# A change to a kernel

A Trainium2 kernel in Tile for eight cores. Each change is traced through the code before it is run; then its result is given, and at the end why.

## The inputs

From the reference program:

~~~python
kernel_name = 'mk_adaln_d1_jaxref_r8_c8486a'
~~~

The reference program's inputs, by name, type and shape, before any split over the cores:

~~~text
L0_attn_x: bfloat16 [8, 256, 128]
L0_attn_Wq: bfloat16 [128, 128]
L0_attn_bq: bfloat16 [128]
L0_attn_Wk: bfloat16 [128, 128]
L0_attn_bk: bfloat16 [128]
L0_attn_Wv: bfloat16 [128, 128]
L0_attn_bv: bfloat16 [128]
L0_attn_Wo: bfloat16 [128, 128]
L0_attn_bo: bfloat16 [128]
L0_ffn_Wr: bfloat16 [128, 8]
L0_ffn_br: bfloat16 [8]
L0_ffn_W1: bfloat16 [8, 128, 512]
L0_ffn_b1: bfloat16 [8, 512]
L0_ffn_g1: bfloat16 [8, 512]
L0_ffn_be1: bfloat16 [8, 512]
L0_ffn_W2: bfloat16 [8, 512, 128]
L0_ffn_b2: bfloat16 [8, 128]
L0_ffn_g2: bfloat16 [8, 128]
L0_ffn_be2: bfloat16 [8, 128]
L0_c: bfloat16 [8, 128]
L0_wmod: bfloat16 [128, 768]
~~~

## The kernel

This version passes the check below. Lines that stand in the diff are not repeated here, as marked.

~~~python
# ... lines 1 to 3 stand in the diff
F32 = mybir.dt.float32
BF = mybir.dt.bfloat16
FP16 = mybir.dt.float16
AF = mybir.ActivationFunctionType
OP = mybir.AluOpType
AX = mybir.AxisListType
EPS = 1e-5
E = 8
def input_shard_spec():
    ax = ("core_a", "core_b", "hbm")
    return {"L0_attn_x": (ax, None, None), "L0_c": (ax, None)}
def _tables():
    t = np.arange(256)
    f = np.arange(128)
    ang = 2 * np.pi * np.outer(t, f) / 256.0
    cf = np.zeros((256, 256), np.float64)
    cf[:, :128] = np.cos(ang)
    cf[:, 128:] = -np.sin(ang)
    cf[:, 128] = np.cos(np.pi * t)
    cf = cf.reshape(128, 512)
    ga, gb, gs = np.cos(ang).T.copy(), np.cos(ang).T.copy(), np.sin(ang).T.copy()
    ga[0] = 0.5
    gb[0] = 0.5 * np.cos(np.pi * t)
    g = np.concatenate([ga, gs, -gs, gb], axis=1)
    hi = np.arange(128)
# ... lines 29 to 56 stand in the diff
            for j in range(2):
                cc.wait_inc(cc.sems[j], 16, acquire=[every[j][:]])
# ... lines 59 to 71 stand in the diff
    Y.dma_start(out=wmod[:], in_=I["wmod"][:, :])
    wqk = cp.tile([128, 256], BF, name="wqk")
    Y.dma_start(out=wqk[:, 0:128], in_=I["attn_Wq"][:, :])
    Y.dma_start(out=wqk[:, 128:256], in_=I["attn_Wk"][:, :])
    brow = cp.tile([1, 3, 128], BF, name="brow")
    for i, k in enumerate(("attn_bq", "attn_bk")):
        P_.dma_start(out=brow[:, i, :], in_=I[k][None, :])
# ... lines 79 to 84 stand in the diff
    wvo = cp.tile([128, 256], BF, name="wvo")
    Y.dma_start(out=wvo[:, 0:128], in_=I["attn_Wv"][:, :])
    g1r = cp.tile([E, 512], BF, name="g1r")
    Y.dma_start(out=g1r[:], in_=I["ffn_g1"][:, :])
    w2 = cp.tile([128, E, 4, 128], BF, name="w2")
# ... lines 90 to 96 stand in the diff
    brr = cp.tile([1, E], BF, name="brr")
    rows2 = cp.tile([E, 3, 128], BF, name="rows2")
    def ldw(h, which):
        es = slice(4 * h, 4 * h + 4)
        if which == 2:
            Y.dma_start(out=w2[:, es, :, :], in_=I["ffn_W2"][es].rearrange("e (p c) d -> p e c d", c=4))
        else:
            Y.dma_start(out=w1[:, es, :], in_=I["ffn_W1"][es].rearrange("e d f -> d e f"))
# ... lines 105 to 111 stand in the diff
    Y.dma_start(out=wr[:], in_=I["ffn_Wr"][:, :])
    Y.dma_start(out=brr[:], in_=I["ffn_br"][None, :])
    ldw(1, 2)
    Y.dma_start(out=brow[:, 2, :], in_=I["attn_bo"][None, :])
    ldw(1, 1)
    for i, k in enumerate(("ffn_b2", "ffn_g2", "ffn_be2")):
        Y.dma_start(out=rows2[:, i, :], in_=I[k][:, :])
    ones = cp.tile([128, 128], BF, name="ones")
    V.memset(ones[:], 1.0)
    epst = cp.tile([128, 1], F32, name="epst")
    V.memset(epst[:], EPS)
    e0 = cp.tile([1, 128], BF, name="e0")
    V.memset(e0[:], 0.0)
# ... lines 125 to 130 stand in the diff
        t = rp.tile([128, 16], F32, name="lnv")
        tv = t[:, 0:var.free_size()]
        S.activation(tv, var, AF.Ln, bias=epst[:])
# ... lines 134 to 140 stand in the diff
            mm_(t[:], ones[:], ones[:], start=True, stop=True)
    with tc.psum_pool(name="psA", bufs=1) as pa:
        warm(30, pa, "w")
        xn = wp.tile([128, 2, 128], FP16, name="xn")
        st = wp.tile([128, 2, 6], F32, name="st")
        mv = wp.tile([128, 2, 2], F32, name="mv")
        rs = wp.tile([128, 2], F32, name="rs")
        for j in range(2):
            V.bn_stats(st[:, j, :], x[:, j, :])
        for j in range(2):
            V.bn_aggr(mv[:, j, :], st[:, j, :])
        rstd(rs[:], mv[:, :, 1])
        ex = wp.tile([128, 1], F32, name="ex")
        S.activation(ex[:], ccol[:], AF.Exp, scale=-1.0)
        for j in range(2):
            V.tensor_scalar(xn[:, j, :], x[:, j, :], mv[:, j, 0:1], rs[:, j:j + 1], OP.subtract, OP.mult)
        V.tensor_scalar_add(ex[:], ex[:], 1.0)
        V.reciprocal(ex[:], ex[:])
        sil = wp.tile([128, 1], BF, name="sil")
        V.tensor_mul(sil[:], ex[:], ccol[:])
        ph = pa.tile([128, 256], F32, name="ph")
        for j in range(2):
            mm_(ph[:], xn[:, j, :], cft[:, j, :], start=j == 0, stop=j == 1)
        pm = pa.tile([128, 6], F32, name="pm")
        for i, s in enumerate((1, 0, 3, 4, 2, 5)):
# ... lines 166 to 181 stand in the diff
        S.copy(ks[:], pq[:, :, 128:256])
        P = wp.tile([128, 4, 128], BF, name="P")
        for a in range(2):
            V.tensor_tensor(P[:, 2 * a:2 * a + 2, :], pq[:, a, None, 0:128].broadcast_to([128, 2, 128]), ks[:], OP.mult)
# ... lines 186 to 226 stand in the diff
    cb1 = wp.tile([128, 1], F32, name="cb1")
    P_.tensor_scalar(cb1[:], cb, 1.0, None, OP.add)
    wb = wp.tile([128, 1], F32, name="wb")
    P_.tensor_tensor(wb[:], sb, cb1[:], OP.subtract)
    P_.tensor_scalar(wb[:], wb[:], 1.0 / 128, None, OP.mult)
    gr, gp, gn = mcol[:, 4:6], wp.tile([128, 2], F32, name="gp"), wp.tile([128, 2], F32, name="gn")
    ge = wp.tile([128, 2], F32, name="ge")
    P_.tensor_scalar(gp[:], gr, 0.25, None, OP.max)
    P_.tensor_scalar(gn[:], gr, -0.25, None, OP.min)
    P_.tensor_scalar(ge[:], gr, 0.0, None, OP.is_ge)
# ... lines 237 to 250 stand in the diff
    for j in range(2):
        mm_(p8[:], xn[:, j, :], rep[j], start=j == 0, stop=j == 1)
    h8 = wp.tile([128, 128], BF, name="h8")
    S.activation(h8[:], p8[:], AF.Identity, scale=ca1[:], bias=sa)
    pt = pB.tile([128, 2, 4, E], F32, name="pt", tag="pt")
    for i, t in enumerate((g1r, be1r)):
        for c in range(4):
            mm_(pt[:, i, c, :], t[:, c:512:4], eyeb[0:E, 0:E], start=True, stop=True)
    pgb = pB.tile([128, 2, 128], F32, name="pgb", tag="pgb")
    pv = pB.tile([128, 128], F32, name="pv", tag="pv")
    bT = wp.tile([128, 2, 4, E], F32, name="bT")
    S.copy(bT[:, 0], pt[:, 0])
    mm_(pv[:], wvo[:, 0:128], h8[:], start=True, stop=True)
    for i in range(2):
        mm_(pgb[:, i, :], ones[:], dgg[:, i, :], start=True, stop=True)
    gab = wp.tile([128, 2, 128], F32, name="gab")
# ... lines 267 to 274 stand in the diff
    bog = wp.tile([1, 128], BF, name="bog")
    g2r = wp.tile([E, 2, 128], BF, name="g2r")
    wrx = cp.tile([128, E], F32, name="wrx")
    wrc = cp.tile([128, E], F32, name="wrc")
    wrf = cp.tile([128, E], F32, name="wrf")
    brf = cp.tile([1, E], F32, name="brf")
    brB = cp.tile([128, E], F32, name="brB")
    Cm = cp.tile([128, 128], F32, name="Cm")
    sbB = cp.tile([128, 128], F32, name="sbB")
    crow = wp.tile([E, 128], BF, name="crow")
    ssum = wp.tile([128, 1], F32, name="ssum")
    scr = wp.tile([128, 256], FP16, name="scr")
    rsum = wp.tile([128, 1], F32, name="rsum")
# ... lines 288 to 359 stand in the diff
        xT = pd.tile([128, 2, 128], F32, name="xT", tag="A", bufs=2)
        for j in range(2):
            mm_(x1T[:, j, :], x[:, j, :], eyeb[:], start=j == 0, stop=False, skip_group_check=True)
            mm_(x1T[:, j, :], bog[:], ones[0:1, :], start=False, stop=False, skip_group_check=True)
        for j in range(2):
            mm_(xT[:, j, :], ones[0:1, :], ones[0:1, :], start=j == 0, stop=False, skip_group_check=True)
        for j in range(2):
            mm_(px[:, j, :], ws[:, j:256:2], M[:], start=False, stop=False, skip_group_check=True)
        for j in range(2):
            mm_(x1T[:, j, :], M[:], ws[:, j:256:2], start=False, stop=j == 1, skip_group_check=True)
        warm(24, pd, "A", 2)
        st2 = wp.tile([128, 2, 6], F32, name="st2")
        mv2 = wp.tile([128, 2, 2], F32, name="mv2")
        rs2 = wp.tile([128, 2], F32, name="rs2")
        xh = wp.tile([128, 2, 128], FP16, name="xh")
        for j in range(2):
            V.bn_stats(st2[:, j, :], px[:, j, :])
        for j in range(2):
            V.bn_aggr(mv2[:, j, :], st2[:, j, :])
        x1f = wp.tile([128, 2, 128], F32, name="x1f")
        S.copy(x1f[:], x1T[:])
        rstd(rs2[:], mv2[:, :, 1])
        h2T = wp.tile([128, 2, 128], BF, name="h2T")
        for j in range(2):
            V.tensor_scalar(xh[:, j, :], px[:, j, :], mv2[:, j, 0:1], rs2[:, j:j + 1], OP.subtract, OP.mult)
            mm_(xT[:, j, :], xh[:, j, :], eyeh, start=False, stop=j == 1, skip_group_check=True)
        S.copy(h2T[:, 0, :], xT[:, 0, :])
        V.tensor_copy(h2T[:, 1, :], xT[:, 1, :])
# ... lines 388 to 394 stand in the diff
        lgt = wp.tile([128, 2, 2], F32, name="lgt")
        gt = wp.tile([128, 2, 2], F32, name="gt")
        gm = wp.tile([128, 2, E], BF, name="gm")
        gm1 = wp.tile([128, 2, E], F32, name="gm1")
        gm2 = wp.tile([128, 2, E], F32, name="gm2")
        mT = wp.tile([E, 4, 128], BF, name="mT")
        gT = wp.tile([E, 2, 128], BF, name="gT")
        g2s = wp.tile([128, 4, 128], BF, name="g2s")
        box = {}
        def pl_():
            box["pl"] = pl = pd.tile([128, 2, E], F32, name="pl", tag="Z")
            for j in range(2):
                mm_(pl[:, j, :], x1f[:, j, :], wrf[:], start=True, stop=True)
        vq, aq = [], []
        def vtiny(n=1):
            for _ in range(n):
                if vq:
                    vq.pop(0)()
        for j in range(2):
            vq.append(lambda j=j: V.scalar_tensor_tensor(lg[:, j, :], box["pl"][:, j, :], rs2[:, j:j + 1], brB[:], OP.mult, OP.add))
        for j in range(2):
            vq.append(lambda j=j: V.max(top[:, j, :], lg[:, j, :]))
        vq.append(lambda: V.tensor_sub(dl[:], top[:, :, 1], top[:, :, 0]))
# ... lines 418 to 423 stand in the diff
            S.activation(lgt[:, 0, :], l1[:], AF.Copy, scale=-1.0)
        def gates2():
            S.activation(gt[:].rearrange("p k j -> p (k j)"), lgt[:].rearrange("p k j -> p (k j)"), AF.Exp)
        def gates3():
            P_.tensor_tensor(gm1[:], m[:, 0], gt[:, 0, :, None].broadcast_to([128, 2, E]), OP.mult)
            P_.tensor_tensor(gm2[:], m[:, 1], gt[:, 1, :, None].broadcast_to([128, 2, E]), OP.mult)
            P_.tensor_tensor(gm[:], gm1[:], gm2[:], OP.add)
        def masksT():
# ... lines 432 to 438 stand in the diff
            for i in range(4):
                mm_(psel[:, i, :], mT[:, i, :], g2r[:, 0, :], start=True, stop=True)
            S.copy(g2s[:], psel[:])
        def gatesT():
            pgT = pd.tile([E, 2, 128], F32, name="pgT", tag="Z")
            for j in range(2):
                mm_(pgT[:, j, :], gm[:, j, :], eyeb[:], start=True, stop=True)
            S.copy(gT[:], pgT[:])
        def zstart():
# ... lines 448 to 586 stand in the diff
        z = wp.tile([128, 2, 2, 128], BF, name="z")
        sz = wp.tile([128, 2, 2, 6], F32, name="sz")
        mz = wp.tile([128, 2, 2, 2], F32, name="mz")
        lz = wp.tile([128, 2, 2], F32, name="lz")
        rz = wp.tile([128, 2, 2], F32, name="rz")
        w = wp.tile([128, 2, 2, 128], BF, name="wz")
        acc = wp.tile([128, 2, 128], F32, name="acc")
        for j in range(2):
            S.activation(z[:, j], Zv[:, :, j, :], AF.Relu)
        def stats(j):
            for k in range(2):
                V.bn_stats(sz[:, j, k, :], z[:, j, k, :])
            for k in range(2):
                V.bn_aggr(mz[:, j, k, :], sz[:, j, k, :])
        def rzs(j):
            S.activation(lz[:, j], mz[:, j, :, 1], AF.Ln, bias=epst[:])
            for k in range(2):
                S.activation(rz[:, j, k:k + 1], lz[:, j, k:k + 1], AF.Exp, scale=-0.5, bias=lgt[:, k, j:j + 1])
        def ws_(j):
            for k in range(2):
                V.scalar_tensor_tensor(w[:, j, k, :], z[:, j, k, :], mz[:, j, k, 0:1], g2v[:, k, j, :], OP.subtract, OP.mult)
        def fin(j):
            V.scalar_tensor_tensor(acc[:, j, :], w[:, j, 0, :], rz[:, j, 0:1], px[:, j, :], OP.mult, OP.add)
            V.scalar_tensor_tensor(mine[j][:], w[:, j, 1, :], rz[:, j, 1:2], acc[:, j, :], OP.mult, OP.add)
        stats(0)
        rzs(0)
        ws_(0)
        stats(1)
        rzs(1)
        fin(0)
        ws_(1)
        fin(1)
    pg_.__exit__(None, None, None)
~~~

## The check

Each version is built for the chip and then run in the instruction-level simulator with its race detector on. The run must end, and the outputs must be finite and agree with the reference within bounds. A version can fail by a data race, a semaphore race, a deadlock, NaN or inf, wrong values, a read of memory that it has not written, or a refusal by the build. The simulator fills memory that was never written with NaN and refuses most reads of bytes that still belong to an earlier tile. Tile gives a tile its slot at its first write; tiles of one tag take their slots in the order in which the code first writes them, while other ready work may be reordered; a deadlock over slots is found when the kernel is built. The race detector takes semaphore waits and drains, with what follows from them, as order. Queue order serves between TensorE's matmuls and transposes, except in the row-tile case below; on another engine it does not order a compute instruction's write after an earlier compute instruction's read, whatever the distance. It also counts as data races, when nothing orders them, two engines on one PSUM bank and 32-partition quadrant, reads included; two matmuls from different row tiles of one tiling mode into one bank and quadrant; and two Pool instructions in which different Q7 cores both read or both write the same 16 partitions, the cores being counted from each operand's start partition. A wait on an engine's compute instruction covers its earlier compute instructions. Most reads of SBUF or PSUM bytes last written under another tensor's name are refused, padding included.

## Change 1, to the kernel above

~~~diff
--- before.py
+++ after.py
@@ -1,3 +1,4 @@
+import ml_dtypes
 import numpy as np
 import concourse.bass as bass
 from concourse import mybir
@@ -29,28 +30,30 @@
     rep = [(2 * hi[:, None] + j == (hi % 8)[None, :]) for j in range(2)]
     mask = (hi // 8)[:, None] == (hi // 8)[None, :]
     c1 = cf.astype(np.float16)
-    c2 = g.astype(np.float16)
+    c2 = (g / 128).astype(np.float16)
     sel = np.zeros((128, 8, 128))
     for e in range(8):
         sel[e, e, :] = 1.0 / 128
+    bf = ml_dtypes.bfloat16
     c3 = np.concatenate([rep[0], rep[1], mask, np.eye(128)], axis=1).astype(np.float16)
-    return c1, c2, c3, sel[:8].reshape(8, 1024).astype(np.float16)
+    return c1, c2, c3, sel[:8].reshape(8, 1024).astype(bf), np.eye(128).astype(bf)
 def kernel(tc, ins, outs):
     nc = tc.nc
     I = {k.replace("L0_", ""): v for k, v in ins.items()}
     out = outs[0]
-    c1np, c2np, c3np, selnp = _tables()
+    c1np, c2np, c3np, selnp, eyenp = _tables()
     c1d = nc.inline_tensor(c1np, name="tab_dft")
     c2d = nc.inline_tensor(c2np, name="tab_idft")
     c3d = nc.inline_tensor(c3np, name="tab_sel")
     c4d = nc.inline_tensor(selnp, name="tab_row")
+    c5d = nc.inline_tensor(eyenp, name="tab_eye")
     nc.scalar.preload_act_table_set("natural_log_exp_and_others")
     with tc.sbuf_pool(name="const", bufs=1) as cp, tc.sbuf_pool(name="work", bufs=1) as wp, \
             tc.sbuf_pool(name="rot", bufs=3) as rp, tc.sbuf_pool(name="ex", bufs=1) as xp:
         mine = [xp.tile([128, 128], BF, name=f"mine{j}") for j in range(2)]
         every = [xp.tile([128, 8, 128], BF, name=f"every{j}") for j in range(2)]
         with tc.manual_schedule():
-            _body(tc, nc, I, c1d, c2d, c3d, c4d, cp, wp, rp, mine)
+            _body(tc, nc, I, c1d, c2d, c3d, c4d, c5d, cp, wp, rp, mine)
         with tc.collective(replica_groups=[list(range(8))], shared_outs=[every[0][:], every[1][:]], sems=2) as cc:
             for j in range(2):
                 cc.remote_dma_broadcast_einops(every[j][:], mine[j][:], remote_sem=cc.sems[j], repeat="R p f -> S p R f")
@@ -59,13 +62,13 @@
         ov = out[:, :, :].rearrange("r (p j) d -> p r j d", j=2)
         for j in range(2):
             nc.sync.dma_start(out=ov[:, :, j, :], in_=every[j][:])
-def _body(tc, nc, I, c1d, c2d, c3d, c4d, cp, wp, rp, mine):
+def _body(tc, nc, I, c1d, c2d, c3d, c4d, c5d, cp, wp, rp, mine):
     V, S, P_, T, Y = nc.vector, nc.scalar, nc.gpsimd, nc.tensor, nc.sync
     mm_ = T.matmul
     x = cp.tile([128, 2, 128], BF, name="x")
     Y.dma_start(out=x[:], in_=I["attn_x"][0].rearrange("(p j) d -> p j d", p=128))
     ccol = cp.tile([128, 1], BF, name="ccol")
-    P_.dma_start(out=ccol[:], in_=I["c"][0:1, :].rearrange("o k -> k o"))
+    Y.dma_start(out=ccol[:], in_=I["c"][0:1, :].rearrange("o k -> k o"))
     wmod = cp.tile([128, 768], BF, name="wmod")
     cft = cp.tile([128, 2, 256], FP16, name="cft")
     Y.dma_start(out=cft[:], in_=c1d[:, :].rearrange("p (j k) -> p j k", j=2))
@@ -79,6 +82,8 @@
     G = cp.tile([128, 4, 256], FP16, name="G")
     Y.dma_start(out=G[:], in_=c2d[:, :].rearrange("p (i t) -> p i t", i=4))
     c3 = cp.tile([128, 512], FP16, name="c3")
+    eyeb = cp.tile([128, 128], BF, name="eyeb")
+    Y.dma_start(out=eyeb[:], in_=c5d[:, :])
     Y.dma_start(out=c3[:], in_=c3d[:, :])
     rep = [c3[:, 0:128], c3[:, 128:256]]
     mask, eyeh = c3[:, 256:384], c3[:, 384:512]
@@ -90,7 +95,6 @@
     w1 = cp.tile([128, E, 512], BF, name="w1")
     be1r = cp.tile([E, 512], BF, name="be1r")
     b1r = cp.tile([E, 512], BF, name="b1r")
-    selt = cp.tile([E, E, 128], FP16, name="selt")
     selb = cp.tile([E, E, 128], BF, name="selb")
     bvc = cp.tile([128, 1], BF, name="bvc")
     wr = cp.tile([128, E], BF, name="wr")
@@ -105,7 +109,7 @@
     ldw(0, 2)
     Y.dma_start(out=be1r[:], in_=I["ffn_be1"][:, :])
     Y.dma_start(out=b1r[:], in_=I["ffn_b1"][:, :])
-    Y.dma_start(out=selt[:], in_=c4d[:, :].rearrange("e (a b) -> e a b", a=E))
+    Y.dma_start(out=selb[:], in_=c4d[:, :].rearrange("e (a b) -> e a b", a=E))
     Y.dma_start(out=wvo[:, 128:256], in_=I["attn_Wo"][:, :])
     ldw(0, 1)
     Y.dma_start(out=bvc[:], in_=I["attn_bv"][:, None])
@@ -125,6 +129,8 @@
     V.memset(e0[:, 0:1], 256.0)
     osc = cp.tile([128, 128], BF, name="osc")
     V.memset(osc[:], 1.0 / 512)
+    saT = cp.tile([128, 128], BF, name="saT")
+    V.memset(saT[:], 0.0)
     onesf = cp.tile([1, 128], F32, name="onesf")
     V.memset(onesf[:], 1.0)
     def rstd(dst, var, p=-0.5):
@@ -134,7 +140,9 @@
         S.activation(dst, tv, AF.Exp, scale=p)
     pg_ = tc.psum_pool(name="psG", bufs=1)
     pG = pg_.__enter__()
-    px = pG.tile([128, 2, 128], F32, name="px")
+    pxs = pG.tile([128, 512], F32, name="pxs")
+    px = pxs[:, 0:256].rearrange("p (j d) -> p j d", j=2)
+    ps2 = pxs[:, 256:272].rearrange("p (e j) -> p e j", e=E)
     def warm(n, pool, tag, bufs=1):
         t = pool.tile([128, 128], F32, name="warm", tag=tag, bufs=bufs)
         for _ in range(n):
@@ -166,16 +174,15 @@
             mm_(pm[:, i:i + 1], wmod[:, s * 128:(s + 1) * 128], sil[:], start=True, stop=True)
         ca1 = wp.tile([128, 1], F32, name="ca1")
         V.tensor_scalar_add(ca1[:], pm[:, 0:1], 1.0)
-        sa256 = wp.tile([128, 1], F32, name="sa256")
-        V.tensor_scalar(sa256[:], pm[:, 1:2], 256.0, None, OP.mult)
+        V.tensor_scalar(saT[:, 0:1], pm[:, 1:2], 256.0, None, OP.mult)
         hf = wp.tile([128, 256], FP16, name="hf")
-        S.activation(hf[:, 1:256], ph[:, 1:256], AF.Copy, scale=ca1[:])
-        V.tensor_scalar(hf[:, 0:1], ph[:, 0:1], ca1[:], sa256[:], OP.mult, OP.add)
+        S.activation(hf[:], ph[:], AF.Copy, scale=ca1[:])
         mcol = wp.tile([128, 6], F32, name="mcol")
         V.tensor_copy(mcol[:], pm[:])
         sa, sb, cb = mcol[:, 1:2], mcol[:, 2:3], mcol[:, 3:4]
         pq = pa.tile([128, 2, 256], F32, name="pq")
         mm_(pq[:, 0, :], e0[:], brow[:, 0:2, :].rearrange("o a b -> o (a b)"), start=True, stop=False)
+        mm_(pq[:, 0, :], saT[:], wqk[:], start=False, stop=False)
         mm_(pq[:, 0, :], hf[:, 0:128], wqk[:], start=False, stop=True)
         mm_(pq[:, 1, :], hf[:, 128:256], wqk[:], start=True, stop=True)
         ks = wp.tile([128, 2, 128], F32, name="ks")
@@ -186,41 +193,55 @@
         pc = pa.tile([128, 256], F32, name="pc")
         for i in range(4):
             mm_(pc[:], P[:, i, :], G[:, i, :], start=i == 0, stop=i == 3)
-        mx = wp.tile([128, 1], F32, name="mx")
-        V.reduce_max(mx[:], pc[:], axis=AX.X)
         nmx = wp.tile([128, 1], F32, name="nmx")
-        V.tensor_scalar(nmx[:], mx[:], -1.0 / 128, None, OP.mult)
+        V.reduce_max(nmx[:], pc[:], axis=AX.X, negate=True)
         sb_ = [wp.tile([128, 256], FP16, name=f"s{i}") for i in range(3)]
-        S.activation(sb_[0][:], pc[:], AF.Exp, bias=nmx[:], scale=1.0 / 128)
-    cur, nxt = sb_[0], sb_[1]
-    rows, cols = 1, 256
-    first = True
-    def swap():
-        nonlocal cur, nxt, first
-        cur, nxt = nxt, (sb_[2] if first else cur)
-        first = False
-    while cols > 1:
-        half = cols // 2
-        a = cur[:].rearrange("p (r c) -> p r c", c=cols)
-        o = nxt[:].rearrange("p (r c) -> p r c", c=half)
-        Lh = a[:, :, 0:half]
-        Rh = a[:, ::-1, half:cols]
-        V.tensor_tensor(o[:, 0:rows, :], Lh, Rh, OP.max)
-        V.tensor_tensor(o[:, rows:2 * rows, :], Lh, Rh, OP.min)
-        swap()
-        d = rows // 2
-        while d >= 1:
-            w = d * half
-            a = cur[:].rearrange("p (g s w) -> p g s w", s=2, w=w)
-            o = nxt[:].rearrange("p (g s w) -> p g s w", s=2, w=w)
-            V.tensor_tensor(o[:, :, 0, :], a[:, :, 0, :], a[:, :, 1, :], OP.max)
-            V.tensor_tensor(o[:, :, 1, :], a[:, :, 0, :], a[:, :, 1, :], OP.min)
-            swap()
-            d //= 2
-        rows, cols = rows * 2, half
-    ws = cur
+        S.activation(sb_[0][:], pc[:], AF.Exp, bias=nmx[:])
     w1e = cp.tile([128, E, 512], BF, name="w1e")
     w2e = cp.tile([128, E, 4, 129], BF, name="w2e")
+    w2s = cp.tile([128, E, 4, 128], BF, name="w2s")
+    mean = wp.tile([128, E, 128], BF, name="mean")
+    def sort():
+        cur, nxt = sb_[0], sb_[1]
+        rows, cols = 1, 256
+        first = True
+        def swap():
+            nonlocal cur, nxt, first
+            cur, nxt = nxt, (sb_[2] if first else cur)
+            first = False
+        n = 0
+        fill = [(e, c) for e in range(6) for c in range(4)]
+        def gap():
+            nonlocal n
+            n += 1
+            if n >= 11 and fill:
+                e, c = fill.pop(0)
+                V.tensor_tensor(w2e[:, e, c, 0:128], w2s[:, e, c, :], mean[:, e, :], OP.subtract)
+        while cols > 1:
+            half = cols // 2
+            a = cur[:].rearrange("p (r c) -> p r c", c=cols)
+            o = nxt[:].rearrange("p (r c) -> p r c", c=half)
+            Lh = a[:, :, 0:half]
+            Rh = a[:, ::-1, half:cols]
+            V.tensor_tensor(o[:, 0:rows, :], Lh, Rh, OP.max)
+            V.tensor_tensor(o[:, rows:2 * rows, :], Lh, Rh, OP.min)
+            gap()
+            swap()
+            d = rows // 2
+            while d >= 1:
+                w = d * half
+                a = cur[:].rearrange("p (g s w) -> p g s w", s=2, w=w)
+                o = nxt[:].rearrange("p (g s w) -> p g s w", s=2, w=w)
+                V.tensor_tensor(o[:, :, 0, :], a[:, :, 0, :], a[:, :, 1, :], OP.max)
+                V.tensor_tensor(o[:, :, 1, :], a[:, :, 0, :], a[:, :, 1, :], OP.min)
+                gap()
+                swap()
+                d //= 2
+            rows, cols = rows * 2, half
+        while fill:
+            e, c = fill.pop(0)
+            V.tensor_tensor(w2e[:, e, c, 0:128], w2s[:, e, c, :], mean[:, e, :], OP.subtract)
+        return cur
     P_.memset(w2e[:, :, :, 128:129], 1.0 / 512)
     bd = wp.tile([128, E, 4, E], BF, name="bd")
     P_.memset(bd[:], 0.0)
@@ -237,14 +258,11 @@
     P_.tensor_tensor(gp[:], gp[:], gn[:], OP.subtract)
     P_.tensor_tensor(gp[:], gp[:], ge[:], OP.mult)
     P_.tensor_tensor(gp[:], gp[:], gn[:], OP.add)
-    eyeb = cp.tile([128, 128], BF, name="eyeb")
-    P_.tensor_copy(eyeb[:], eyeh)
     dgg = wp.tile([128, 2, 128], BF, name="dgg")
     for i in range(2):
         P_.tensor_scalar(dgg[:, i, :], eyeb[:], gp[:, i:i + 1], None, OP.mult)
     Lm = wp.tile([128, 128], BF, name="Lm")
     P_.tensor_scalar(Lm[:], eyeb[:], cb1[:], wb[:], OP.mult, OP.add)
-    P_.tensor_copy(selb[:], selt[:])
     psB = tc.psum_pool(name="psB", bufs=1)
     pB = psB.__enter__()
     p8 = pB.tile([128, 128], F32, name="p8", tag="pv")
@@ -267,8 +285,6 @@
     S.copy(gab[:], pgb[:])
     S.copy(bT[:, 1], pt[:, 1])
     bvf = wp.tile([128, 1], F32, name="bvf")
-    w2s = cp.tile([128, E, 4, 128], BF, name="w2s")
-    nmean = wp.tile([128, E, 128], BF, name="nmean")
     vf = wp.tile([128, 128], F32, name="vf")
     vb = wp.tile([128, 128], BF, name="vb")
     wog = wp.tile([128, 128], BF, name="wog")
@@ -288,72 +304,92 @@
     lsum = wp.tile([128, 1], F32, name="lsum")
     M = wp.tile([128, 128], BF, name="M")
     pcr = pB.tile([E, 128], F32, name="pcr")
-    def scale_g1(e):
+    def scale_pool(e):
         P_.tensor_tensor(w2s[:, e], w2[:, e], bT[:, 0, :, e, None].broadcast_to([128, 4, 128]), OP.mult)
-    def prep(e):
-        pw = pB.tile([128, 512], F32, name="pw", tag="pw", bufs=2)
+    def scale_act(e):
+        for c in range(4):
+            S.activation(w2s[:, e, c, :], w2[:, e, c, :], AF.Copy, scale=bT[:, 0, c, e:e + 1])
+    pws = {}
+    def pw1(e):
+        pws[e] = pw = pB.tile([128, 512], F32, name="pw", tag="pw", bufs=2)
         mm_(pw[:], Lm[:], w1[:, e, :], start=True, stop=False)
         mm_(pw[:], selb[:, e, :], b1r[:], start=False, stop=True)
-        pmn = pB.tile([128, 128], F32, name="pmn", tag="pmn")
+    def pmean(e):
+        pws[8 + e] = pmn = pB.tile([128, 128], F32, name="pmn", tag="pmn")
         for c in range(4):
             mm_(pmn[:], osc[:], w2s[:, e, c, :], start=c == 0, stop=c == 3)
-        S.copy(w1e[:, e, :], pw[:])
-        S.activation(nmean[:, e, :], pmn[:], AF.Copy, scale=-1.0)
-        pw2 = pB.tile([128, 4, 128], F32, name="pw2", tag="pw", bufs=2)
-        mm_(pw2[:], eyeb[:], w2s[:, e], start=True, stop=False)
-        mm_(pw2[:], eyeb[:], nmean[:, e, None, :].broadcast_to([128, 4, 128]), start=False, stop=True)
-        S.copy(w2e[:, e, :, 0:128], pw2[:])
-    scale_g1(0)
+        S.copy(mean[:, e, :], pmn[:])
+    def ew1(e):
+        S.copy(w1e[:, e, :], pws[e][:])
+    scale_pool(0)
     P_.tensor_copy(bvf[:], bvc[:])
-    S.activation(vf[:], pv[:], AF.Identity, bias=bvf[:])
-    S.activation(scr[:], sb_[0][:], AF.Copy, accum_out=ssum[:])
-    S.activation(lsum[:], ssum[:], AF.Ln)
-    S.activation(rsum[:], lsum[:], AF.Exp, scale=-1.0)
-    prep(0)
-    scale_g1(1)
+    scale_pool(2)
     P_.tensor_tensor(vb[:], vf[:], mask, OP.mult)
     P_.tensor_tensor(wog[:], wvo[:, 128:256], gab[:, 0], OP.mult)
-    for e in range(4):
-        P_.tensor_copy(bd[:, e, :, e], bT[:, 1, :, e])
-    prep(1)
-    scale_g1(2)
-    pM = pB.tile([128, 128], F32, name="pM", tag="pv")
-    mm_(pM[:], vb[:], wog[:], start=True, stop=True)
-    S.activation(M[:], pM[:], AF.Copy, scale=rsum[:])
-    for e in range(4, 8):
-        P_.tensor_copy(bd[:, e, :, e], bT[:, 1, :, e])
-    prep(2)
-    scale_g1(3)
+    scale_pool(4)
     P_.tensor_copy(wrx[:], wr[:])
     P_.tensor_scalar(wrc[:], wr[:], cb1[:], None, OP.mult)
     P_.tensor_scalar(Cm[:], eyeh, -1.0 / 128, None, OP.add)
     P_.tensor_copy(sbB[:], sb.broadcast_to([128, 128]))
     P_.tensor_copy(brf[:], brr[:])
-    prep(3)
-    scale_g1(4)
+    scale_pool(6)
+    for e in range(8):
+        P_.tensor_copy(bd[:, e, :, e], bT[:, 1, :, e])
+    P_.tensor_tensor(bog[:], brow[:, 2, :], gab[0:1, 0], OP.mult)
+    P_.tensor_tensor(g2r[:], rows2[:, 1:3, :], gab[0:E, None, 1].broadcast_to([E, 2, 128]), OP.mult)
+    pw1(0)
+    scale_act(1)
+    pmean(0)
+    pw1(1)
+    ew1(0)
+    S.activation(vf[:], pv[:], AF.Identity, bias=bvf[:])
+    ew1(1)
+    pmean(1)
+    pw1(2)
+    pmean(2)
+    S.activation(scr[:], sb_[0][:], AF.Copy, accum_out=ssum[:])
+    S.activation(lsum[:], ssum[:], AF.Ln)
+    S.activation(rsum[:], lsum[:], AF.Exp, scale=-1.0)
+    ew1(2)
+    scale_act(3)
+    pw1(3)
+    pM = pB.tile([128, 128], F32, name="pM", tag="pv")
+    mm_(pM[:], vb[:], wog[:], start=True, stop=True)
+    pmean(3)
+    S.activation(M[:], pM[:], AF.Copy, scale=rsum[:])
+    ew1(3)
+    pmean(4)
+    pw1(4)
+    scale_act(5)
     pr = pB.tile([128, 2, E], F32, name="pr", tag="pt")
     mm_(pr[:, 0, :], Cm[:], wrc[:], start=True, stop=True)
     mm_(pr[:, 1, :], sbB[:], wrx[:], start=True, stop=False)
     mm_(pr[:, 1, :], onesf[:], brf[:], start=False, stop=True)
+    ew1(4)
+    pmean(5)
+    pw1(5)
     S.copy(wrf[:], pr[:, 0])
     S.copy(brB[:], pr[:, 1])
-    prep(4)
-    P_.tensor_tensor(bog[:], brow[:, 2, :], gab[0:1, 0], OP.mult)
-    scale_g1(5)
-    prep(5)
-    scale_g1(6)
-    prep(6)
-    scale_g1(7)
-    P_.tensor_tensor(g2r[:], rows2[:, 1:3, :], gab[0:E, None, 1].broadcast_to([E, 2, 128]), OP.mult)
+    ew1(5)
+    pmean(6)
+    pw1(6)
+    scale_act(7)
+    ew1(6)
+    pmean(7)
+    pw1(7)
+    ew1(7)
     for j in range(2):
         mm_(px[:, j, :], eyeb[:], x[:, j, :], start=j == 0, stop=False, skip_group_check=True)
         mm_(px[:, j, :], ones[0:1, :], bog[:], start=False, stop=False, skip_group_check=True)
-    prep(7)
+    for e in (6, 7):
+        P_.tensor_tensor(w2e[:, e, :, 0:128], w2s[:, e], mean[:, e, None, :].broadcast_to([128, 4, 128]), OP.subtract)
     mm_(pcr[:], eyeb[0:E, 0:E], rows2[:, 0, :], start=True, stop=False)
     for e in range(E):
         for c in range(4):
             mm_(pcr[:], bd[:, e, c, :], w2[:, e, c, :], start=False, stop=e == E - 1 and c == 3)
     S.copy(crow[:], pcr[:])
+    warm(40, pB, "pgb")
+    ws = sort()
     psB.__exit__(None, None, None)
     with tc.psum_pool(name="psD", bufs=1) as pd:
         x1T = pd.tile([128, 2, 128], F32, name="x1T", tag="Z")
@@ -388,7 +424,8 @@
         h2 = h2T[:].rearrange("p j t -> p (j t)")
         lg = wp.tile([128, 2, E], F32, name="lg")
         top = wp.tile([128, 2, E], F32, name="top")
-        m = wp.tile([128, 2, 2, E], BF, name="m")
+        m = wp.tile([128, 2, 2, E], F32, name="m")
+        mb = wp.tile([128, 2, 2, E], BF, name="mb")
         dl = wp.tile([128, 2], F32, name="dl")
         el = wp.tile([128, 2], F32, name="el")
         l1 = wp.tile([128, 2], F32, name="l1")
@@ -418,6 +455,7 @@
         vq.append(lambda: V.tensor_tensor(m[:, 0], lg[:], top[:, :, 0:1].broadcast_to([128, 2, E]), OP.is_equal))
         vq.append(lambda: V.tensor_tensor(m[:, 1], lg[:], top[:, :, 1:2].broadcast_to([128, 2, E]), OP.is_ge))
         vq.append(lambda: V.tensor_tensor(m[:, 1], m[:, 1], m[:, 0], OP.subtract))
+        vq.append(lambda: V.tensor_copy(mb[:], m[:]))
         def gates():
             S.activation(el[:], dl[:], AF.Exp)
             S.activation(l1[:], el[:], AF.Ln, bias=1.0)
@@ -432,7 +470,7 @@
             pmT = pd.tile([E, 4, 128], F32, name="pmT", tag="Z")
             for k in range(2):
                 for j in range(2):
-                    mm_(pmT[:, 2 * k + j, :], m[:, k, j, :], eyeb[:], start=True, stop=True)
+                    mm_(pmT[:, 2 * k + j, :], mb[:, k, j, :], eyeb[:], start=True, stop=True)
             S.copy(mT[:], pmT[:])
         def selg2():
             psel = pd.tile([128, 4, 128], F32, name="psel", tag="Z")
@@ -448,139 +486,146 @@
             box["Z"] = Z = pd.tile([128, 4, 128], F32, name="Z", tag="Z")
             for i in range(4):
                 mm_(Z[:, i, :], mT[:, i, :], crow[:], start=i == 0, stop=False, skip_group_check=True)
-        mm = wp.tile([128, E, 2, 2], F32, name="mm")
+        mm = wp.tile([128, E, 2], F32, name="mm")
         As = wp.tile([128, E, 2, 128], BF, name="As")
         m2 = wp.tile([128, E, 2], F32, name="m2")
         v1 = wp.tile([128, E, 2], F32, name="v1")
         r1 = wp.tile([128, E, 2], F32, name="r1")
-        mr = wp.tile([128, E, 2, 2], BF, name="mr")
-        pool_sq = (1, 3, 5)
-        dve_relu = (0, 1, 3, 5, 7)
+        mr = wp.tile([128, E, 2, 2], F32, name="mr")
+        dg = wp.tile([128, E, 2, 2, 128], BF, name="dg")
+        pool_sq = (0, 2, 4)
+        dve_relu = (0, 1, 7)
         R, SQ, AA, P1 = {}, {}, {}, {}
         def mm1(e):
             P1[e] = p1 = pd.tile([128, 4, 256], F32, name="p1", bufs=2)
             for c in range(4):
                 mm_(p1[:, c, :], w1e[:, e, c:512:4], h2, start=True, stop=True)
         def relu(e):
-            R[e] = r = rp.tile([128, 4, 256], BF, name="r")
-            SQ[e] = rp.tile([128, 4, 256], BF, name="sq")
-            S.activation(r[:, 0:2], P1[e][:, 0:2], AF.Relu)
+            R[e] = r = rp.tile([128, 4, 256], BF, name="r", bufs=4)
+            SQ[e] = rp.tile([128, 4, 256], BF, name="sq", bufs=4)
             if e in dve_relu:
+                S.activation(r[:, 0:2], P1[e][:, 0:2], AF.Relu)
                 V.tensor_scalar(r[:, 2:4], P1[e][:, 2:4], 0.0, None, OP.max)
-                vtiny()
+                vtiny(2)
             else:
-                S.activation(r[:, 2:4], P1[e][:, 2:4], AF.Relu)
-            (P_ if e in pool_sq else V).tensor_tensor(SQ[e][:], r[:], r[:], OP.mult)
-            vtiny(2)
+                S.activation(r[:], P1[e][:], AF.Relu)
+            if e in pool_sq:
+                P_.tensor_tensor(SQ[e][:], r[:], r[:], OP.mult)
+            else:
+                for h in range(2):
+                    V.tensor_tensor(SQ[e][:, 2 * h:2 * h + 2], r[:, 2 * h:2 * h + 2], r[:, 2 * h:2 * h + 2], OP.mult)
+                    vtiny(2)
         def mm2(e):
             AA[e] = A = pd.tile([128, 2, 130], F32, name="A", tag="A", bufs=2)
             for j in range(2):
                 for c in range(4):
                     mm_(A[:, j, 0:129], R[e][:, c, j * 128:(j + 1) * 128], w2e[:, e, c, :], start=c == 0, stop=c == 3)
+            S.copy(As[:, e], A[:, :, 0:128])
+            V.tensor_copy(mm[:, e, :], A[:, :, 128])
         def sq(e):
             for j in range(2):
                 for c in range(4):
-                    mm_(AA[e][:, j, 129:130], SQ[e][:, c, j * 128:(j + 1) * 128], osc[:, 0:1], start=c == 0, stop=c == 3)
-            S.copy(As[:, e], AA[e][:, :, 0:128])
-            V.tensor_copy(mm[:, e], AA[e][:, :, 128:130])
+                    mm_(ps2[:, e, j:j + 1], SQ[e][:, c, j * 128:(j + 1) * 128], osc[:, 0:1], start=False, stop=c == 3, skip_group_check=True)
         def var_ops(es):
-            n = es.stop - es.start
-            return [lambda: V.tensor_mul(m2[:, es], mm[:, es, :, 0], mm[:, es, :, 0]),
-                    lambda: V.tensor_sub(v1[:, es], mm[:, es, :, 1], m2[:, es]),
+            return [lambda: V.tensor_mul(m2[:, es], mm[:, es], mm[:, es]),
+                    lambda: V.tensor_sub(v1[:, es], ps2[:, es], m2[:, es]),
                     lambda: V.tensor_scalar(v1[:, es], v1[:, es], 0.0, None, OP.max)]
         def rs_ops(es):
             rstd(r1[:, es].rearrange("p a b -> p (a b)"), v1[:, es].rearrange("p a b -> p (a b)"))
         def dg_ops(es):
-            n = es.stop - es.start
-            dg = rp.tile([128, 4, 2, 2, 128], BF, name="dg", bufs=2)
             ops = []
-            for k in range(2):
-                ops.append(lambda k=k: V.tensor_tensor(mr[:, es, k, :], m[:, k, :, es].rearrange("p j e -> p e j"), r1[:, es], OP.mult))
-            for i in range(n):
-                ops.append(lambda i=i: V.tensor_tensor(
-                    dg[:, i].rearrange("p k j d -> p (k j) d"), eyeb[:, None, :].broadcast_to([128, 4, 128]),
-                    mr[:, es.start + i].rearrange("p k j -> p (k j)")[:, :, None].broadcast_to([128, 4, 128]), OP.mult))
-            return ops, dg
-        def selmm(es, dg, last):
+            for e in range(es.start, es.stop):
+                for j in range(2):
+                    for k in range(2):
+                        ops.append(lambda e=e, k=k, j=j: V.tensor_scalar(
+                            dg[:, e, k, j, :], eyeb[:], m[:, k, j, e:e + 1], r1[:, e, j:j + 1], OP.mult, OP.mult))
+            return ops
+        def selmm(es, last=False):
             Z = box["Z"]
-            n = es.stop - es.start
-            for j in range(2):
-                for k in range(2):
-                    for i in range(n):
-                        mm_(Z[:, 2 * k + j, :], dg[:, i, k, j, :], As[:, es.start + i, j, :], start=False, stop=last and i == n - 1, skip_group_check=True)
-        G1, G2, G3 = slice(0, 4), slice(4, 7), slice(7, 8)
+            for e in range(es.start, es.stop):
+                for j in range(2):
+                    for k in range(2):
+                        mm_(Z[:, 2 * k + j, :], dg[:, e, k, j, :], As[:, e, j, :], start=False, stop=last and e == es.stop - 1, skip_group_check=True)
+        G1, G2, G3, G4 = slice(0, 3), slice(3, 5), slice(5, 7), slice(7, 8)
         mm1(0)
         pl_()
         relu(0)
         mm1(1)
         relu(1)
         mm2(0)
-        sq(0)
         mm1(2)
         relu(2)
+        vtiny(3)
         gates()
+        mm2(1)
+        sq(1)
+        mm1(3)
         vq.append(lambda: V.tensor_add(lgt[:, 1, :], dl[:], lgt[:, 0, :]))
-        mm2(1)
-        masksT()
-        sq(1)
+        relu(3)
         vtiny(8)
         gates2()
-        mm1(3)
-        relu(3)
+        masksT()
         gates3()
         mm2(2)
-        selg2()
-        sq(2)
+        sq(0)
         mm1(4)
         relu(4)
+        selg2()
         mm2(3)
-        gatesT()
         sq(3)
         mm1(5)
+        relu(5)
+        gatesT()
+        mm2(4)
+        sq(2)
+        zstart()
+        for j in range(2):
+            mm_(px[:, j, :], gT[:, j, :], g2r[:, 1, :], start=False, stop=False, skip_group_check=True)
         vq += var_ops(G1)
+        mm1(6)
+        relu(6)
+        vtiny(8)
+        rs_ops(G1)
+        mm2(5)
+        sq(4)
+        sq(5)
+        vq += var_ops(G2)
         vtiny(1)
-        relu(5)
-        vtiny(4)
-        rs_ops(G1)
-        mm2(4)
-        zstart()
-        for j in range(2):
-            mm_(px[:, j, :], gT[:, j, :], g2r[:, 1, :], start=False, stop=j == 1, skip_group_check=True)
-        sq(4)
-        mm1(6)
-        ops, dg1 = dg_ops(G1)
-        vq += ops
-        relu(6)
-        vtiny(4)
-        mm2(5)
+        vq += dg_ops(G1)
+        vtiny(6)
         mm1(7)
-        selmm(G1, dg1, False)
-        vtiny(8)
         relu(7)
-        sq(5)
+        rs_ops(G2)
+        vtiny(20)
+        selmm(G1)
         mm2(6)
         sq(6)
-        vq += var_ops(G2)
-        vtiny(4)
-        rs_ops(G2)
+        vq += var_ops(G3)
+        ops = dg_ops(G2)
+        vtiny(1)
+        for o in ops[0:2]:
+            o()
+        vtiny(1)
+        for o in ops[2:4]:
+            o()
+        vtiny(1)
+        for o in ops[4:8]:
+            o()
+        rs_ops(G3)
         mm2(7)
         sq(7)
-        ops, dg2 = dg_ops(G2)
-        vq += ops
-        vtiny(2)
-        vq2 = var_ops(G3)
-        vq2[0]()
-        vtiny(1)
-        vq2[1]()
-        vtiny(1)
-        vq2[2]()
-        rs_ops(G3)
-        vtiny(9)
-        selmm(G2, dg2, False)
-        ops, dg3 = dg_ops(G3)
-        for o in ops:
+        selmm(G2)
+        vq += var_ops(G4)
+        ops = dg_ops(G3)
+        for n_, o in enumerate(ops):
             o()
-        selmm(G3, dg3, True)
+            if n_ % 2:
+                vtiny(1)
+        rs_ops(G4)
+        selmm(G3)
+        for o in dg_ops(G4):
+            o()
+        selmm(G4, True)
         Z = box["Z"]
         Zv = Z[:].rearrange("p (k j) d -> p k j d", k=2)
         g2v = g2s[:].rearrange("p (k j) d -> p k j d", k=2)
~~~

### Trace

1. Hunks in diff order.
 - Import and tables: `ml_dtypes`; `c2` divided by 128; `sel` in bf16; a new bf16 identity `c5d`.
 - `_body` signature and loads: `ccol` moves to the sync queue; `eyeb` is loaded by DMA; `selt` goes and `selb` is loaded directly.
 - `saT` [128,128] zeroed by VectorE; `pxs` [128,512] F32 holds `px` (columns 0:256) and `ps2` (256:272).
 - `hf` is one activation; the sa term goes through `saT` in the `pq[:, 0, :]` group.
 - `nmx` is a negated reduce; the exp scale is dropped.
 - The sort becomes `sort()`, called late, with VectorE fills of `w2e` for experts 0 to 5.
 - `prep` is split into `pw1`, `pmean` and `ew1`, `scale_g1` becomes `scale_pool` and `scale_act`, and the calls are re-ordered.
 - Gating: `m` F32 with a bf16 copy `mb`.
 - Expert loop: `r` and `sq` with four buffers, `ps2` for squares, `mm` [128,E,2], `dg` whole, groups G1 to G4.

2. Tables and loads. `sel` is `[8, 1024]` bf16 into `selb` `[8, 8, 128]` bf16, and `eyenp` is `[128,128]` bf16 into `eyeb`. Neither DMA casts, so the sync queue may carry them. The first printed reader of `eyeb` is the `mm_(pt...)` group, after the load. `G` shrinks by 128 and the score loses `scale=1.0 / 128`; `nmx` is then minus the max of the scaled score. These agree.

3. The sa term. Before, column 0 of `hf` was `ph*ca1 + 256*sa`. Now `hf` is `ph*ca1`, and `saT` column 0 holds 256·sa, with zeros elsewhere from `V.memset(saT[:], 0.0)`. `mm_(pq[:, 0, :], saT[:], wqk[:], start=False, stop=False)` adds 256·sa times `wqk` to output row 0 only, the same algebra. Its place between the `start=True` and `stop=True` matmuls keeps one group. The bf16 rounding of 256·sa is of the size already present in the weights.

4. `ps2` in px's bank: does a matmul without start leave stale sums? `pxs` is 2 KiB, one bank. `mm_(px[:, j, :], eyeb[:], x[:, j, :], start=j == 0, ...)` runs first in it and clears the bits of the whole bank on all four quadrants, as the Trainium skill's PSUM page says. Later px writes set columns 0:256 only. For each (e, j), c=0 of `sq(e)` therefore overwrites its own column and c=1..3 add. No later start occurs in the bank. VectorE reads of `px` and `ps2` share one tile with the writes, so same-bank pairs are ordered.

5. psB banks: pv, pt, pgb, pcr, pmn at one each and pw at two make 7; pG adds 1, giving 8. The pw slots: `pw1(0)` takes slot 0, `pw1(1)` slot 1, and `pw1(2)` needs `ew1(0)`, which stands before it. `pw1(3)` needs `ew1(1)`, printed earlier; `pw1(7)` needs `ew1(5)`, also earlier. No cycle over slots arises there. `warm(40, pB, "pgb")` comes after `S.copy(gab[:], pgb[:])`.

6. The sort: `sb_[0]` is read by `S.activation(scr[:], sb_[0][:], ...)`. The first `swap()` gives cur=sb1, nxt=sb2; the second gives cur=sb2, nxt=sb1. Slot sb0 is never overwritten. The fills read `w2s` and `mean` for e=0..5, and all `pmean` calls precede `ws = sort()`. Experts 6 and 7 are filled by Pool after `pmean(7)`. All of `w2e` is written.

7. The re-ordered block: each read against its writer in code order.
 - `scale_pool(0)` reads `w2` and `bT[:, 0]`, written by `S.copy(bT[:, 0], pt[:, 0])` earlier.
 - `P_.tensor_copy(bvf[:], bvc[:])` is loaded.
 - `scale_pool(2)` is like the first.
 - `P_.tensor_tensor(vb[:], vf[:], mask, OP.mult)` reads `vf`. Who has written it? The old line `S.activation(vf[:], pv[:], AF.Identity, bias=bvf[:])` stood directly after the `bvf` copy and is removed. The new copy of it stands after `pw1(0)`, `scale_act(1)`, `pmean(0)`, `pw1(1)`, `ew1(0)`, a long way below the `vb` line.

8. Does anything else write `vf` first? `vf = wp.tile([128, 128], F32, name="vf")` is allocated only a few lines above, in a bufs=1 pool and under its own name. Lines left out between its allocation and the block cannot hold another writer, since the diff shows that stretch apart from the plain allocations at 275 to 287, which are printed. The helpers `scale_pool`, `scale_act`, `pw1`, `pmean` and `ew1` are defined but touch `w2s`, `pw`, `pmn`, `mean` and `w1e`, not `vf`. No earlier write exists.

9. Could the tracking place the ScalarE write ahead of the Pool read? Dependencies come from the access history in traced order. At the `vb` instruction the history of `vf` has no write, so Pool takes no wait on ScalarE; the later activation is a write after a read and is ordered behind the multiply. Pool's queue would issue `vb` after `scale_pool(2)`, with the F32 bytes of `vf` never written, on every schedule. The tile also has no first write at that point to give it a slot. Either way the access is a read of an unwritten tile.

10. The rest of the block: `wog` reads `gab`, `bd` reads `bT[:, 1]`, and `bog` and `g2r` read `gab`, all written earlier by ScalarE. `pM` reads `vb` and `wog`, which come earlier. `M` reads `rsum`, written just above it. `wrx`, `wrc`, `Cm`, `sbB` and `brf` precede the `pr` matmuls. Only `vf` is out of order.

11. Expert loop. SQ slots: `sq(0)` and `sq(1)` stand before `relu(4)`, `sq(2)` before `relu(6)`, and `sq(3)` before `relu(7)`. G1's variance operations are appended after `sq(0)`, `sq(1)` and `sq(2)`, and the `vtiny` calls in `relu(6)` run all three before `rs_ops(G1)`. The remaining two of G2's run in `vtiny(6)`, and `vtiny(20)` empties the list before `selmm(G1)`. `V.tensor_copy(mb[:], m[:])` is queued before `masksT()` and drained by `vtiny(8)`. Lines 418 to 423 are partly left out, but the queue count is small enough for that.

12. Weighing. Steps 2 to 6 and 11 close. The one fault is `vb` reading `vf` ahead of its only write; it is certain, and it comes before any output is formed. NaN reaching `M` would only be a consequence, and a slot deadlock at build is a less direct reading of the same fault. The forecast is that the kernel will be refused for a read of memory never written.

Verdict before the run: it reads memory that it has not written, or goes out of bounds (chance of passing: 3 in 100).

### Result

The version read memory that it had not written, or went out of bounds.

~~~text
concourse.bass_interp.WorkerFailure: Worker process crashed during simulation: 1 (exit code 1), 2 (exit code 1), 3 (exit code 1), 4 (exit code 1), 5 (exit code 1), 6 (exit code 1), 7 (exit code 1), 8 (exit code 1)
Worker 1 raised RuntimeError: Attempt to read data for sbuf tensor vf_324 (id: 68) accessed memory that's uninitialized
(The other workers' errors are in this exception's `raised`, and on stderr.)
~~~

## Trying a fix

Steps 7 to 9 found this fault: `vf_324` in the message is the `vf` that the Pool multiply into `vb` reads before its only writer. The repair traces the unchanged `pw1(0)` to `S.activation(vf[:], ...)` run before that multiply, which preserves each engine's own order.

~~~diff
--- before.py
+++ after.py
@@ -325,4 +325,10 @@
     P_.tensor_copy(bvf[:], bvc[:])
     scale_pool(2)
+    pw1(0)
+    scale_act(1)
+    pmean(0)
+    pw1(1)
+    ew1(0)
+    S.activation(vf[:], pv[:], AF.Identity, bias=bvf[:])
     P_.tensor_tensor(vb[:], vf[:], mask, OP.mult)
     P_.tensor_tensor(wog[:], wvo[:, 128:256], gab[:, 0], OP.mult)
@@ -338,10 +344,4 @@
     P_.tensor_tensor(bog[:], brow[:, 2, :], gab[0:1, 0], OP.mult)
     P_.tensor_tensor(g2r[:], rows2[:, 1:3, :], gab[0:E, None, 1].broadcast_to([E, 2, 128]), OP.mult)
-    pw1(0)
-    scale_act(1)
-    pmean(0)
-    pw1(1)
-    ew1(0)
-    S.activation(vf[:], pv[:], AF.Identity, bias=bvf[:])
     ew1(1)
     pmean(1)
~~~

`vf` is now written after `bvf` and before `vb`, so Pool waits for ScalarE. The moved calls need only `bT[:, 0]`, loaded weights and `scale_pool(0)`, all earlier. No tile or slot is added, and `pv` is still read before `pM` takes its slot. The remaining risk is a fault that the first one hid: `ps2` accumulating without start in the bank of `px`, or the changed bf16 rounding. Both look sound, so passing is likely. Chance of passing: 81 in 100.

The patched version passed the check.

The run confirms that the moved block closes the fault; the patched version was not run on a chip. The patch cures it, adds no order beyond the wait that `vb` needs, and gives up no part of the change. "The moved calls need only `bT[:, 0]`, loaded weights and `scale_pool(0)`" is false: they also read `Lm`, `osc`, `selb`, `pv` and `bvf`, all written earlier.

## Why change 1 failed

The deciding rule comes from Tile's model: dependencies follow the access history in traced order, so a write traced after a read can only be ordered behind it. Before the change the activation stood directly after the `bvf` copy, ahead of the multiply, which protected it.

On a chip the fault would do harm too (not run): the Trainium skill's architecture page says that engines synchronize only through semaphores, and here the only order puts the write last, so `vb`, then `M`, come from stale bytes.

The trace in hindsight. The forecast was right, by the real cause, which steps 7 to 9 decided. Step 11 has two false statements. "Lines 418 to 423 are partly left out": the diff's context prints them all. "drained by `vtiny(8)`": nine operations stand in `vq`; `relu(0)` takes two, `relu(1)` six, and `vtiny(3)` takes the ninth, the `mb` copy. Step 2 has another: "The first printed reader of `eyeb` is the `mm_(pt...)` group". The Pool lines `P_.tensor_scalar(dgg[:, i, :], eyeb[:], gp[:, i:i + 1], None, OP.mult)` and the one that writes `Lm` read `eyeb` earlier; they too come after the load. None of these touches the finding. The `pw` slots, the stale-sum question in `ps2` and the `SQ` buffers are settled for the simulator by the patched version's pass, since it keeps those lines, with the `pw1` and `ew1` calls in the same order among themselves. No second fault showed.

To carry over. When a block of calls is re-ordered by engine, list for each read the write whose value it needs, and check that this write comes earlier in the code: Tile makes no wait for a write traced after the read.
